# A change to a kernel

A Trainium2 kernel in raw Bass. Each change is traced through the code before it is run; then its result is given, and at the end why.

## The inputs

From the reference program:

~~~python
kernel_name = 'mk_audio_tower_d4_tok_audfeat256_r4_e63757'
~~~

The reference program's inputs, by name, type and shape:

~~~text
x: float32 [32, 256, 64]
L0_tok_w: float32 [5, 1, 64]
L0_tok_b: float32 [64]
L0_tok_gamma: float32 [64]
L0_tok_beta: float32 [64]
L0_tok_alpha: float32 [64]
L0_attn_W_alpha: float32 [64, 64]
L0_attn_W_beta: float32 [64, 64]
L0_attn_W_unary: float32 [64, 64]
L0_attn_b_unary: float32 [64]
L0_attn_W_r: float32 [64, 64]
L0_ffn_router_w: float32 [8, 64]
L0_ffn_w1: float32 [8, 64, 64]
L0_ffn_b1: float32 [8, 64]
L0_ffn_w2: float32 [8, 64, 64]
L0_ffn_b2: float32 [8, 64]
L1_attn_W: float32 [64, 64]
L1_ffn_gamma: float32 [64]
L1_ffn_beta: float32 [64]
L1_ffn_Wr: float32 [64, 8]
L1_ffn_br: float32 [8]
L1_ffn_W1: float32 [8, 64, 128]
L1_ffn_b1: float32 [8, 128]
L1_ffn_W2: float32 [8, 128, 64]
L1_ffn_b2: float32 [8, 64]
L2_attn_ln_gamma: float32 [64]
L2_attn_ln_beta: float32 [64]
L2_attn_W_qkv: float32 [768, 64]
L2_attn_W_gate: float32 [256, 64]
L2_attn_b_gate: float32 [256]
L2_attn_W_final: float32 [64, 256]
L2_attn_b_final: float32 [64]
L2_ffn_w1s: float32 [255, 64]
L2_ffn_b1s: float32 [255]
L2_ffn_w2s: float32 [255, 64, 64]
L2_ffn_b2s: float32 [255, 64]
L3_attn_Q: float32 [8, 64, 64]
L3_attn_E: float32 [8, 64, 64]
L3_ffn_Wq_pk: float32 [64, 512]
L3_ffn_pk_keys: float32 [2, 64, 8, 32]
L3_ffn_Wq: float32 [64, 512]
L3_ffn_keys_table: float32 [32768, 64]
L3_ffn_values_table: float32 [32768, 64]
L3_ffn_Wo: float32 [512, 64]
~~~

## The kernel

This version passes the check below. Parts that the changes do not touch are left out, as marked.

~~~python
from contextlib import ExitStack
import numpy as np
import concourse.bass as bass
from concourse import mybir
ALU = mybir.AluOpType
# ... lines 6 to 11 stand in the diff
GS = 4
GROUPS = SEQS // GS
TOK = GS * T
FB = F + 1
EXPERTS = 8
H2, D2 = 8, 32
NODES = 255
TREE_DEPTH = 7
PER = 8
HEADS = 8
KEYS = 64
TOPK = 16
CHUNKS = KEYS * KEYS // 128
# ... lines 25 to 30 stand in the diff
    return {
        "ident": (128, 128), "mean128": (128, 128), "off_diag": (128, 128), "upper": (128, 128),
        "causal": (128, 128),
        "tok_w": (128, TAPS * F), "tok_b": (128, F), "tok_gamma": (128, F), "tok_beta": (128, F),
        "tok_alpha": (128, F),
        "wa": (F, F), "wb": (F, F), "wu": (FB, F), "wr": (F, F),
        "m0_router": (FB, EXPERTS), "m0_w1": (FB, EXPERTS * F), "m0_w2": (128, EXPERTS * F),
# ... lines 38 to 48 left out
def lay_out(inp):
# ... lines 50 to 86 left out
    pack = np.zeros((128, sum(c for _, c in cols.values())), f)
    at = 0
    for name, (nr, nc_) in cols.items():
        assert d[name].shape == (nr, nc_), (name, d[name].shape)
        pack[:nr, at:at + nc_] = d[name]
        at += nc_
    x = np.concatenate([np.zeros((SEQS, 1, F), f), inp["x"], np.zeros((SEQS, 2, F), f)], 1)
    win = np.stack([x[:, k:k + 2 * T:2, :] for k in range(TAPS)], 2)
# ... lines 95 to 101 stand in the diff
        for p in range(2):
            head[h, p * DK:(p + 1) * DK, 64 + p * KEYS:64 + (p + 1) * KEYS] = inp["L3_ffn_pk_keys"][p, :, h, :].T
        head[h, :, 192:256] = inp["L3_ffn_Wq"][:, h * F:(h + 1) * F]
        head[h, :, 256:320] = inp["L3_ffn_Wo"][h * F:(h + 1) * F, :]
    table = np.concatenate([inp["L3_ffn_keys_table"], inp["L3_ffn_values_table"]], 1)
    table = table.reshape(HEADS, CHUNKS, 128, 2 * F).transpose(0, 2, 1, 3).reshape(HEADS, 128, CHUNKS * 2 * F)
    sel = np.zeros((2, KEYS, CHUNKS, 2, KEYS), f)
    for c in range(CHUNKS):
# ... lines 110 to 116 stand in the diff
class Memory:
    pass
def spread(ap, axis, n):
    ap = ap.unsqueeze(axis)
    shape = list(ap.shape)
    shape[axis] = n
    return ap.to_broadcast(shape)
def chain_of(eng, sem):
    count = [0]
    def link(ins):
        count[0] += 1
        ins.then_inc(sem, 1)
        eng.wait_ge(sem, count[0])
    return link
class Norm:
    def __init__(self, m, name, src, dst, turned, bank=0, eps=LN_EPS):
        self.m, self.src, self.dst, self.turned, self.bank, self.eps = m, src, dst, turned, bank, eps
        self.var, self.std = m.sem(f"{name}_var"), m.sem(f"{name}_std")
        if turned is not None:
            self.normed, self.inps, self.ready = (m.sem(f"{name}_{x}") for x in ("normed", "turned_in_psum", "turned"))
    def dve_normalize(self, v, link):
# ... lines 138 to 144 left out
        v.tensor_scalar(m.var[:], m.moments[:, :, 1], self.eps, None, ALU.add).then_inc(self.var, 1)
# ... lines 146 to 159 left out
    def act_copy(self, a):
        a.wait_ge(self.inps, 1)
        a.copy(self.turned[0:F, :], self.m.ps[0:F, self.bank, :]).then_inc(self.ready, 1)
def layer0_tokens(nc, m, g):
    loaded, parts, sums, var, std, own = (m.sem("tok_" + x) for x in (
        "window_loaded", "partial_moments", "moments_in_psum", "var", "std", "dve"))
    with nc.Block() as block:
        @block.sync
        def _(sp):
            sp.dma_start(m.window[:].rearrange("p b k -> p (b k)"), m.dram["win"][g]).then_inc(loaded, 16)
        @block.vector
        def _(v):
            link = chain_of(v, own)
            v.wait_ge(loaded, 16)
# ... lines 174 to 184 left out
            v.tensor_tensor(m.small[:, GS:2 * GS], m.small[:, GS:2 * GS], m.moments[:, :, 1], ALU.add).then_inc(parts, 1)
# ... lines 186 to 189 left out
            v.tensor_scalar(m.var[:], m.var[:], TOK_EPS, None, ALU.add).then_inc(var, 1)
# ... lines 191 to 201 left out
        def _(pe):
            pe.wait_ge(parts, 1)
            pe.matmul(m.ps[:, 0, 0:2 * GS], m.w["mean128"], m.small[:, 0:2 * GS], start=True, stop=True).then_inc(sums, 1)
        @block.scalar
        def _(a):
            a.wait_ge(var, 1)
            a.activation(m.std[:], m.var[:], ACT.Sqrt).then_inc(std, 1)
def layer0_attention(nc, m, g):
    norm = Norm(m, "l0a", m.h, m.n, m.nT)
    proj, copied, scored, masked, mixed, mixed_sb, out, own = (m.sem("l0a_" + x) for x in (
        "projected", "projections_copied", "scores", "scores_masked", "mixed", "mixed_copied", "out", "dve"))
    aT, bT = m.big[0:F, 0, :], m.big[0:F, 1, :]
    un, sT, mixT = m.big[:, 2, 0:GS * F], m.big[:, 3, :], m.big[0:F, 4, :]
    with nc.Block() as block:
        @block.tensor
        def _(pe):
# ... lines 218 to 225 left out
            for b in range(GS):
                at = slice(b * T, (b + 1) * T)
# ... lines 228 to 230 left out
            for b in range(GS):
                at = slice(b * T, (b + 1) * T)
# ... lines 233 to 239 left out
        def _(a):
            norm.act_root(a)
            norm.act_copy(a)
            a.wait_ge(proj, 1)
            a.copy(aT, m.ps[0:F, 1, :]).then_inc(copied, 1)
            a.copy(bT, m.ps[0:F, 2, :]).then_inc(copied, 1)
            a.wait_ge(mixed, 1)
            a.copy(mixT, m.ps[0:F, 5, :]).then_inc(mixed_sb, 1)
        @block.vector
        def _(v):
# ... lines 250 to 260 left out
def mixture(nc, m, which):
# ... lines 262 to 267 left out
    logits, shifted, exped, hidden, acted, out, folded, own = (m.sem(f"{name}_{x}") for x in (
# ... lines 269 to 272 left out
    with nc.Block() as block:
        @block.tensor
        def _(pe):
# ... lines 276 to 294 left out
        def _(a):
            if which:
                first.act_root(a)
            norm.act_root(a)
            norm.act_copy(a)
            a.wait_ge(shifted, 1)
            a.activation(tmp, tmp, ACT.Exp).then_inc(exped, 1)
            for u in range(units):
                a.wait_ge(hidden, u + 1)
                a.activation(act[:, u, :], m.ps[:, 2 + u % 2, :], ACT.Gelu).then_inc(acted, 1)
# ... lines 305 to 342 left out
    proj, copied, scored, maxed, exped, turned, turned_sb, out, own = (m.sem("l1a_" + x) for x in (
        "projected", "projection_copied", "scores", "max", "exp", "probs_turned", "probs_copied", "out", "dve"))
    xT, p, pT = m.big[0:F, 0, :], m.big[:, 1, :], m.big[:, 2, :]
    mx, total = m.small[:, 0:GS], m.small[:, GS:2 * GS]
    scale = F ** -0.5
# ... lines 348 to 394 left out
def layer2_attention(nc, m, g):
    norm = Norm(m, "l2a", m.h, m.n, m.nT, bank=0)
    norm2 = Norm(m, "l2a_own", m.n, m.n2, m.mT, bank=1)
    proj, copied, gated, scored, maxed, exped, vready, mixed, ogated, out, own = (m.sem("l2a_" + x) for x in (
        "projected", "projections_copied", "gate_tanh", "scores", "max", "exp", "values_scaled", "mixed", "gated",
        "out", "dve"))
    qT, kT, gT, og = m.big[:, 0:2, :], m.big[:, 2:4, :], m.big[:, 4:6, :], m.big[:, 6:8, :]
    scale = D2 ** -0.5
    pr = m.probs
    mx, total, rinv = (m.small[:, 16 * i:16 * (i + 1)] for i in range(3))
    with nc.Block() as block:
# ... lines 406 to 449 left out
        def _(a):
# ... lines 451 to 457 left out
            for pair in range(2):
                a.wait_ge(maxed, pair + 1)
                for i in range(16):
                    r, b, s = i // 4, i // 2 % 2, i % 2
                    a.activation(pr[:, pair, r, b, s, :], m.ps[:, 4 * pair + r, (i % 4) * T:(i % 4 + 1) * T], ACT.Exp,
                                 bias=m.l2max[:, pair, i:i + 1], scale=scale,
                                 accum_out=m.l2sum[:, pair, i:i + 1]).then_inc(exped, 1)
        @block.vector
        def _(v):
# ... lines 467 to 485 left out
            for pair in range(2):
                v.wait_ge(exped, 16 * (pair + 1))
                link(v.reciprocal(rinv, m.l2sum[:, pair, :]))
                for b in range(2):
                    vals = m.values[:, 2 * pair + b, :].rearrange("p (s r d) -> p s r d", s=2, r=4)
# ... lines 491 to 499 left out
def layer2_tree(nc, m, g):
    norm = Norm(m, "l2t", m.h, m.n, m.nT)
    scored, absed, acted, product, weighted, summed, own = (m.sem("l2t_" + x) for x in (
        "scores", "abs", "gelu", "products", "weighted", "summed", "dve"))
    right, ind, gate = m.tree[:, 0], m.tree[:, 1], m.tree[:, 2]
    scores = m.ps[:, 0:2, :].rearrange("p k (b n) -> p (k b) n", b=2)
    steps = [(b, c) for b in range(GS) for c in range((NODES + 1) // PER // 2)]
    with nc.Block() as block:
        @block.tensor
        def _(pe):
# ... lines 510 to 515 left out
            for i, (b, c) in enumerate(steps):
                if i >= 3:
                    pe.wait_ge(weighted, i - 2)
                for k in range(2):
                    n = min(PER, NODES - (2 * c + k) * PER) * F
                    at = (2 * c + k) * PER * F
# ... lines 522 to 525 left out
        def _(a):
            norm.act_root(a)
            norm.act_copy(a)
            a.wait_ge(scored, 1)
            a.activation(gate, scores, ACT.Abs).then_inc(absed, 1)
            a.wait_ge(absed, 1)
            a.activation(gate, gate, ACT.Gelu).then_inc(acted, 1)
        @block.vector
        def _(v):
# ... lines 535 to 546 left out
            for i, (b, c) in enumerate(steps):
# ... lines 548 to 551 left out
                v.tensor_tensor(m.weighted[:, i % 3, 0:n, :],
                                m.ps[:, 2 + 2 * (i % 3):4 + 2 * (i % 3), :].rearrange("p k (n f) -> p (k n) f", f=F)[:, 0:n, :],
                                spread(gate[:, b, 2 * c * PER:2 * c * PER + n], 2, F), ALU.mult).then_inc(weighted, 1)
# ... lines 555 to 560 left out
        def _(pool):
            for i, (b, c) in enumerate(steps):
                n = min(2 * PER, NODES - 2 * c * PER)
                pool.wait_ge(weighted, i + 1)
                if c:
                    pool.wait_ge(summed, i)
                    pool.tensor_tensor(m.summed[:, b, 0:n, :], m.summed[:, b, 0:n, :], m.weighted[:, i % 3, 0:n, :],
                                       ALU.add).then_inc(summed, 1)
                else:
                    pool.tensor_copy(m.summed[:, b], m.weighted[:, i % 3]).then_inc(summed, 1)
def layer3_attention(nc, m, g):
    norm = Norm(m, "l3a", m.h, m.n, m.nT)
    proj, copied, evals, ecopied, omega, masked, out, own = (m.sem("l3a_" + x) for x in (
        "queries", "queries_copied", "values", "values_copied", "omega", "omega_masked", "out", "dve"))
    qT = m.big
    with nc.Block() as block:
        @block.tensor
        def _(pe):
# ... lines 579 to 584 left out
            pe.wait_ge(copied, HEADS)
            for b in range(GS):
                nb = m.nT[0:F, b * T:(b + 1) * T]
                if b >= 1:
                    pe.wait_ge(ecopied, b)
                pe.matmul(m.ps[:, 3, :], nb, m.w["a3_e"], start=True, stop=True).then_inc(evals, 1)
                for half in range(2):
                    i = 2 * b + half
                    if i >= 2:
                        pe.wait_ge(masked, i - 1)
# ... lines 595 to 597 left out
                for half in range(2):
                    pe.wait_ge(masked, 2 * b + half + 1)
# ... lines 600 to 605 left out
        def _(a):
            norm.act_root(a)
            norm.act_copy(a)
            for h in range(HEADS):
                a.wait_ge(proj, h + 1)
                a.copy(qT[0:F, h, :], m.ps[0:F, 1 + h % 2, :]).then_inc(copied, 1)
            for b in range(GS):
                a.wait_ge(evals, b + 1)
                if b >= 2:
                    a.wait_ge(out, b - 1)
                a.copy(m.evals[:, b % 2, :], m.ps[:, 3, :]).then_inc(ecopied, 1)
        @block.vector
        def _(v):
            link = chain_of(v, own)
            norm.dve_normalize(v, link).then_inc(norm.normed, 1)
            for b in range(GS):
                for half in range(2):
                    v.wait_ge(omega, 2 * b + half + 1)
                    if b >= 1:
                        v.wait_ge(out, b)
                    v.tensor_tensor(m.omega[:, half, :].rearrange("p (k t) -> p k t", t=T),
                                    m.ps[:, 4 + half, :].rearrange("p (k t) -> p k t", t=T),
                                    spread(m.w["upper"], 1, 4), ALU.mult).then_inc(masked, 1)
            v.wait_ge(out, GS)
            link(v.tensor_tensor(m.h[:], m.h[:], m.ps[:, 6, 0:GS * F].rearrange("p (b f) -> p b f", b=GS), ALU.add))
def layer3_input(nc, m, g):
    norm = Norm(m, "l3i", m.h, m.n, m.nT)
    own, kept = m.sem("l3i_dve"), m.sem("l3i_kept")
    with nc.Block() as block:
        @block.tensor
        def _(pe):
            norm.pe_turn(pe)
        @block.scalar
        def _(a):
            norm.act_root(a)
            a.wait_ge(norm.inps, 1)
            a.copy(m.nT_all[:, bass.ts(g, TOK)], m.ps[0:F, 0, :]).then_inc(kept, 1)
            a.wait_ge(kept, 1)
        @block.vector
        def _(v):
            link = chain_of(v, own)
            norm.dve_normalize(v, link).then_inc(norm.normed, 1)
# ... lines 648 to 824 stand in the diff
        sems = {}
        def sem(name):
# ... lines 827 to 838 stand in the diff
        m.h_all = sb(ctx, "h_all", [128, SEQS * F])
        m.nT_all = sb(ctx, "nT_all", [F, SEQS * T])
        m.big = sb(ctx, "big", [128, 8, TOK])
        cols = pack_columns()
        m.packed = sb(ctx, "packed", [128, sum(c for _, c in cols.values())])
        m.w, at = {}, 0
        for name, (nr, n) in cols.items():
            m.w[name] = m.packed[0:nr, at:at + n]
            at += n
        with ExitStack() as phase:
# ... lines 849 to 863 left out
            m.values = sb(phase, "values", [128, GS, H2 * D2])
# ... lines 865 to 874 left out
            loaded = sem("weights_loaded")
            with nc.Block() as block:
                @block.sync
                def _(sp):
                    sp.dma_start(m.packed[:], pack).then_inc(loaded, 16)
                    sp.dma_start(m.tree_w2[:], tree_w2).then_inc(loaded, 16)
                    sp.wait_ge(loaded, 32)
                @block.vector
                def _(v):
                    v.memset(m.nT[F:FB, :], 1.0)
                    v.memset(m.mT[F:FB, :], 1.0)
                    v.memset(m.ones[:], 1.0)
            with nc.Fori(0, groups) as g:
                for layer in layers:
                    layer(nc, m, g)
                layer3_input(nc, m, g)
                nc.all_engine_barrier(sems_to_clear=used())
# ... lines 892 to 914 stand in the diff
                m.outw = sb(phase, "outw", [128, GS, F])
                loaded = sem("selectors_loaded")
                with nc.Block() as block:
                    @block.sync
# ... lines 919 to 929 stand in the diff
            def _(sp):
                n = groups * GS
                sp.dma_start(out[0:n].rearrange("b t f -> t b f"), m.h_all[:, 0:n * F].rearrange("t (b f) -> t b f", f=F)).then_inc(stored, 16)
                sp.wait_ge(stored, 16)
def kernel(**inputs):
    import concourse.bacc as bacc
# ... lines 936 to 942 stand in the diff
    return r.results[0]["out_dram"]
~~~

## The check

Each version is built for the chip and then run in the instruction-level simulator with its race detector on. The run must end, and the outputs must be finite and agree with the reference within bounds. A version can fail by a data race, a semaphore race, a deadlock, NaN or inf, wrong values, a read of memory that it has not written, or a refusal by the build. The simulator fills memory that was never written with NaN and refuses most reads of bytes that still belong to an earlier tile.

## Change 1, to the kernel above

~~~diff
--- before.py
+++ after.py
@@ -6,6 +6,7 @@
 ACT = mybir.ActivationFunctionType
 AX = mybir.AxisListType
 F32 = mybir.dt.float32
+F16 = mybir.dt.float16
 SEQS, T_IN, F = 32, 256, 64
 T = T_IN // 2
 TAPS = 5
@@ -25,6 +26,10 @@
 DK = 32
 BANKS = 8
 LOWEST = -3.0e38
+PIECE = 8
+SHIFT = 40.0
+EXP_ZERO = -87.3
+SCORE_MIN = -30000.0
 LN_EPS = 1e-5
 TOK_EPS = 1e-3
 def pack_columns():
@@ -95,7 +100,7 @@
     win = win.reshape(GROUPS, GS, T, TAPS * F).transpose(0, 2, 1, 3)
     tree_w2 = np.concatenate([inp["L2_ffn_w2s"].transpose(1, 0, 2).reshape(F, -1),
                               inp["L2_ffn_b2s"].reshape(1, -1)], 0)
-    head = np.zeros((HEADS, F, 320), f)
+    head = np.zeros((HEADS + 1, F, 320), f)
     wq_pk = inp["L3_ffn_Wq_pk"].reshape(F, 2, HEADS, DK)
     for h in range(HEADS):
         head[h, :, 0:64] = wq_pk[:, :, h, :].reshape(F, 64)
@@ -110,7 +115,7 @@
         for j in range(2):
             sel[0, :, c, j, :] = np.eye(KEYS)
             sel[1, 2 * c + j, c, j, :] = 1
-    sel = sel.reshape(128, CHUNKS * 128)
+    sel = sel.reshape(128, CHUNKS * 128).astype(np.float16)
     arrays = {"pack": pack, "win": win.reshape(GROUPS, T, GS * TAPS * F), "tree_w2": tree_w2, "head": head,
               "table": table, "sel": sel}
     return {k: np.ascontiguousarray(v) for k, v in arrays.items()}
@@ -648,177 +653,427 @@
             link(v.tensor_copy(m.h_all[:, bass.ts(g, GS * F)], m.h[:].rearrange("p b f -> p (b f)")))
 LAYERS = [layer0_tokens, layer0_attention, layer0_mixture, layer1_attention, layer1_mixture,
           layer2_attention, layer2_tree, layer3_attention]
-def load_head(nc, m, h):
-    loaded = m.sem("head_loaded")
+def stairs():
+    return [(0, 1, 16), (1, 1, 8), (2, 2, 5), (4, 4, 3), (8, 8, 1)]
+class Memory3:
+    NAMES = ("weights_loaded", "input", "query_in_psum", "query", "attn_query", "scores_in_psum", "scores", "best16",
+             "exp16", "factor", "scores_shifted", "scores_turned", "factor_spread", "high", "low", "factor_copied",
+             "sum", "exp", "weights", "product", "kv", "kv_turned", "values", "masked", "attn_max", "attn_exp",
+             "probs_turned", "probs_copied", "mixed", "mixed_copied", "out", "out_added", "dve", "output_weights")
+    def __init__(self, m, groups, heads):
+        self.m, self.groups, self.heads = m, groups, heads
+        self.s = {n: m.sem("pk_" + n) for n in self.NAMES}
+        self.links = 0
+    def pe_queries(self, pe, k):
+        m, s = self.m, self.s
+        pe.wait_ge(s["weights_loaded"], 16 * k)
+        pe.wait_ge(s["input"], k)
+        if k > 1 or m.backs:
+            pe.wait_ge(s["values"], k)
+            pe.wait_ge(s["masked"], k)
+        pe.matmul(m.ps[0:F, 6, :], m.front[:, 0:64], m.x[:], start=True, stop=True)
+        pe.matmul(m.ps[0:F, 7, :], m.front[:, 192:256], m.x[:], start=True, stop=True).then_inc(s["query_in_psum"], 1)
+    def pe_scores(self, pe, k):
+        m, s = self.m, self.s
+        pe.wait_ge(s["query"], k)
+        for b in range(GS):
+            last = pe.matmul(m.ps[:, 6, b * 128:(b + 1) * 128], m.qT[:, b * T:(b + 1) * T], m.front[:, 64:192],
+                             start=True, stop=True)
+        last.then_inc(s["scores_in_psum"], 1)
+    def pe_turn_scores(self, pe, k):
+        m, s = self.m, self.s
+        pe.wait_ge(s["scores_shifted"], k)
+        for b in range(GS):
+            at = slice(b * T, (b + 1) * T)
+            last = pe.transpose(m.ps[:, 6, at], m.sc[:, at], m.w["ident"])
+        last.then_inc(s["scores_turned"], 1)
+        pe.wait_ge(s["factor"], k)
+        if m.backs:
+            pe.wait_ge(s["out_added"], k)
+        else:
+            pe.wait_ge(s["attn_query"], k)
+        for b in range(GS):
+            at = slice(b * T, (b + 1) * T)
+            last = pe.matmul(m.ps[:, 7, at], m.factor[:, b:b + 1].to_broadcast([128, 128]), m.w["ident"],
+                             start=True, stop=True)
+        last.then_inc(s["factor_spread"], 1)
+    def pe_sum(self, pe, u, c):
+        m, s = self.m, self.s
+        n = u * CHUNKS + c
+        if n >= 4:
+            pe.wait_ge(s["weights"], n - 3)
+        if u == 1 and c == 0:
+            pe.wait_ge(s["high"], 1)
+            pe.wait_ge(s["low"], 1)
+        sel = m.sel[:, c * 128:(c + 1) * 128]
+        pe.matmul(m.ps[:, c % 4, :], sel, m.high[:, u, :], start=True, stop=False)
+        pe.matmul(m.ps[:, c % 4, :], sel, m.low[:, u, :], start=False, stop=True).then_inc(s["sum"], 1)
+    def pe_product(self, pe, u, c):
+        m, s = self.m, self.s
+        if u == 0 and c % PIECE == 0:
+            loaded = m.table_loaded[c // PIECE]
+            pe.wait_ge(loaded, 16)
+            pe.sem_clear(loaded)
+        pe.wait_ge(s["weights"], u * CHUNKS + c + 1)
+        if u == 1 and c == 0:
+            pe.wait_ge(s["kv"], 1)
+        pe.matmul(m.ps[:, 4 + u, :], m.table[:, c * 128:(c + 1) * 128], m.wts[:, (u * CHUNKS + c) % 3, :],
+                  start=c == 0, stop=c == CHUNKS - 1).then_inc(s["product"], 1)
+    def pe_attention_scores(self, pe, k, q):
+        m, s = self.m, self.s
+        pe.wait_ge(s["kv"], k)
+        if k > 1:
+            pe.wait_ge(s["high"], k - 1)
+            pe.wait_ge(s["low"], k - 1)
+            pe.wait_ge(s["factor_copied"], k - 1)
+        for b in range(GS):
+            at = slice(b * T, (b + 1) * T)
+            pe.transpose(m.ps[:, 6, at], m.kvT[:, at], m.w["ident"])
+            last = pe.matmul(m.ps[:, 7, at], m.aT[:, q, at], m.kvT[0:F, at], start=True, stop=True)
+        last.then_inc(s["kv_turned"], 1)
+    def pe_turn_probs(self, pe, k):
+        m, s = self.m, self.s
+        pe.wait_ge(s["attn_exp"], GS * k)
+        if m.fronts:
+            pe.wait_ge(s["attn_query"], k)
+        for b in range(GS):
+            at = slice(b * T, (b + 1) * T)
+            last = pe.transpose(m.ps[:, 7, at], m.probs3[:, at], m.w["ident"])
+        last.then_inc(s["probs_turned"], 1)
+    def pe_mix(self, pe, k):
+        m, s = self.m, self.s
+        pe.wait_ge(s["probs_copied"], k)
+        for b in range(GS):
+            at = slice(b * T, (b + 1) * T)
+            last = pe.matmul(m.ps[0:F, 7, at], m.vals[:, b, :], m.probsT[:, at], start=True, stop=True)
+        last.then_inc(s["mixed"], 1)
+    def pe_out(self, pe, k, q):
+        m, s = self.m, self.s
+        pe.wait_ge(s["mixed_copied"], k)
+        for b in range(GS):
+            last = pe.matmul(m.ps[:, 7, b * F:(b + 1) * F], m.mixT[:, b * T:(b + 1) * T], m.wo[:, q, :],
+                             start=True, stop=True)
+        last.then_inc(s["out"], 1)
+    def act_input(self, a, k, group):
+        m, s = self.m, self.s
+        if k > 1:
+            a.wait_ge(s["query_in_psum"], k - 1)
+        a.copy(m.x[:], m.nT_all[:, bass.ts(group, TOK)]).then_inc(s["input"], 1)
+    def act_queries(self, a, k, q):
+        m, s = self.m, self.s
+        a.wait_ge(s["query_in_psum"], k)
+        a.copy(m.qT[:], m.ps[0:F, 6, :]).then_inc(s["query"], 1)
+        a.copy(m.aT[:, q, :], m.ps[0:F, 7, :]).then_inc(s["attn_query"], 1)
+    def act_scores(self, a, k):
+        m, s = self.m, self.s
+        a.wait_ge(s["scores_in_psum"], k)
+        a.copy(m.sc[:], m.ps[:, 6, :]).then_inc(s["scores"], 1)
+    def act_exp16(self, a, k):
+        m, s = self.m, self.s
+        a.wait_ge(s["best16"], k)
+        a.activation(m.e16[:], m.v16[:], ACT.Exp)
+        a.activation(m.efloor[:], m.floor[:], ACT.Exp, bias=m.shift[:, 1:2]).then_inc(s["exp16"], 1)
+    def act_high(self, a, k, q):
+        m, s = self.m, self.s
+        a.wait_ge(s["scores_turned"], k)
+        a.copy(m.high[:, q, :], m.ps[:, 6, :]).then_inc(s["high"], 1)
+    def act_exp(self, a, u, c):
+        m, s = self.m, self.s
+        n = u * CHUNKS + c
+        a.wait_ge(s["sum"], n + 1)
+        if n >= 3:
+            a.wait_ge(s["weights"], n - 2)
+        a.activation(m.exps[:, n % 3, :], m.ps[:, c % 4, :], ACT.Exp, bias=m.shift[:, 0:1]).then_inc(s["exp"], 1)
+    def act_attention(self, a, k):
+        m, s = self.m, self.s
+        a.wait_ge(s["attn_max"], k)
+        for b in range(GS):
+            at = slice(b * T, (b + 1) * T)
+            a.activation(m.probs3[:, at], m.msk[:, at], ACT.Exp, bias=m.amax[:, b:b + 1], scale=F ** -0.5,
+                         accum_out=m.asum[:, b:b + 1]).then_inc(s["attn_exp"], 1)
+    def act_probs(self, a, k):
+        m, s = self.m, self.s
+        a.wait_ge(s["probs_turned"], k)
+        a.copy(m.probsT[:], m.ps[:, 7, :]).then_inc(s["probs_copied"], 1)
+    def act_mixed(self, a, k):
+        m, s = self.m, self.s
+        a.wait_ge(s["mixed"], k)
+        a.copy(m.mixT[:], m.ps[0:F, 7, :]).then_inc(s["mixed_copied"], 1)
+    def link(self, v, ins):
+        self.links += 1
+        ins.then_inc(self.s["dve"], 1)
+        v.wait_ge(self.s["dve"], self.links)
+    def dve_weights(self, v, u, c):
+        m, s = self.m, self.s
+        n = u * CHUNKS + c
+        v.wait_ge(s["exp"], n + 1)
+        if n >= 3:
+            v.wait_ge(s["product"], n - 2)
+        v.scalar_tensor_tensor(m.wts[:, n % 3, :], m.ps[:, c % 4, :], 0.0, m.exps[:, n % 3, :], ALU.is_ge,
+                               ALU.mult).then_inc(s["weights"], 1)
+    def scores_by_half(self):
+        return self.m.sc[:].rearrange("p (i k) -> p i k", k=KEYS)
+    def dve_first8(self, v, k, half):
+        m, s = self.m, self.s
+        v.wait_ge(s["scores"], k)
+        for i in range(half * GS, (half + 1) * GS):
+            last = v.max(m.top[:, i, 0:8], self.scores_by_half()[:, i, :])
+        self.link(v, last)
+    def dve_strike8(self, v, half):
+        m = self.m
+        for i in range(half * GS, (half + 1) * GS):
+            last = v.match_replace(out=m.rest[:, i, :], in_to_replace=m.top[:, i, 0:8],
+                                   in_values=self.scores_by_half()[:, i, :], imm_value=LOWEST)
+        self.link(v, last)
+    def dve_second8(self, v, half):
+        m = self.m
+        for i in range(half * GS, (half + 1) * GS):
+            last = v.max(m.top[:, i, 8:16], m.rest[:, i, :])
+        self.link(v, last)
+    def dve_candidates(self, v):
+        m = self.m
+        self.link(v, v.tensor_tensor(m.topd[:], m.top[:], m.top[:, :, 0:1].to_broadcast([128, 2 * GS, TOPK]), ALU.subtract))
+        pairs = m.topd[:].rearrange("p (b s) r -> p b s r", s=2)
+        at = 0
+        for a0, na, nb in stairs():
+            last = v.tensor_tensor(m.cand[:, :, at:at + na * nb].rearrange("p b (x y) -> p b x y", x=na),
+                                   spread(pairs[:, :, 0, a0:a0 + na], 3, nb), spread(pairs[:, :, 1, 0:nb], 2, na), ALU.add)
+            at += na * nb
+        self.link(v, last)
+    def dve_best16(self, v, part):
+        m = self.m
+        for b in range(GS):
+            if part == 0:
+                last = v.max(m.v16[:, b, 0:8], m.cand[:, b, :])
+            elif part == 1:
+                last = v.match_replace(out=m.cand2[:, b, :], in_to_replace=m.v16[:, b, 0:8], in_values=m.cand[:, b, :],
+                                       imm_value=LOWEST)
+            else:
+                last = v.max(m.v16[:, b, 8:16], m.cand2[:, b, :])
+        self.link(v, last)
+    def dve_floor(self, v, k):
+        m, s = self.m, self.s
+        self.link(v, v.tensor_scalar(m.floor[:], m.v16[:, :, TOPK - 1], 1.0 + 2.0 ** -19, -2.0 ** -22, ALU.mult, ALU.add))
+        v.tensor_scalar(m.floor[:], m.floor[:], EXP_ZERO, None, ALU.max).then_inc(s["best16"], 1)
+        v.wait_ge(s["best16"], k)
+    def dve_shift_scores(self, v, k):
+        m, s = self.m, self.s
+        byhalf = self.scores_by_half()
+        self.link(v, v.tensor_tensor(byhalf, byhalf, m.top[:, :, 0:1].to_broadcast([128, 2 * GS, KEYS]), ALU.subtract))
+        second = m.sc[:].rearrange("p (b s k) -> p b s k", s=2, k=KEYS)[:, :, 1, :]
+        self.link(v, v.tensor_tensor(second, second, spread(m.floor[:], 2, KEYS), ALU.subtract))
+        v.tensor_scalar(m.sc[:], m.sc[:], SCORE_MIN, None, ALU.max).then_inc(s["scores_shifted"], 1)
+    def dve_factor(self, v, k):
+        m, s = self.m, self.s
+        v.wait_ge(s["exp16"], k)
+        self.link(v, v.tensor_reduce(m.sum16[:], m.e16[:], AX.X, ALU.add))
+        self.link(v, v.reciprocal(m.sum16[:], m.sum16[:]))
+        v.tensor_tensor(m.factor[:], m.sum16[:], m.efloor[:], ALU.mult).then_inc(s["factor"], 1)
+    def dve_low(self, v, k, q):
+        m, s = self.m, self.s
+        v.wait_ge(s["high"], k)
+        v.tensor_tensor(m.low[:, q, :], m.ps[:, 6, :], m.high[:, q, :], ALU.subtract).then_inc(s["low"], 1)
+    def dve_factor_copy(self, v, k, q):
+        m, s = self.m, self.s
+        v.wait_ge(s["factor_spread"], k)
+        v.tensor_copy(m.factorT[:, q, :], m.ps[:, 7, :]).then_inc(s["factor_copied"], 1)
+    def dve_kv(self, v, k, q):
+        m, s = self.m, self.s
+        if k > 1:
+            v.wait_ge(s["product"], CHUNKS * (k - 1))
+        v.tensor_tensor(m.kvT[:], m.ps[:, 4 + q, :], m.factorT[:, q, :], ALU.mult).then_inc(s["kv"], 1)
+    def dve_values(self, v, k):
+        m, s = self.m, self.s
+        v.wait_ge(s["kv_turned"], k)
+        v.tensor_copy(m.vals[:], m.ps[:, 6, :].rearrange("p (b c) -> p b c", b=GS)[:, :, F:2 * F]).then_inc(s["values"], 1)
+        v.tensor_tensor(m.msk[:].rearrange("p (b t) -> p b t", b=GS), m.ps[:, 7, :].rearrange("p (b t) -> p b t", b=GS),
+                        spread(m.w["causal"], 1, GS), ALU.add).then_inc(s["masked"], 1)
+    def dve_attention_max(self, v, k):
+        m, s = self.m, self.s
+        v.wait_ge(s["masked"], k)
+        self.link(v, v.tensor_reduce(m.amax[:], m.msk[:].rearrange("p (b t) -> p b t", b=GS), AX.X, ALU.max))
+        v.tensor_scalar(m.amax[:], m.amax[:], -F ** -0.5, None, ALU.mult).then_inc(s["attn_max"], 1)
+    def dve_out(self, v, k, group):
+        m, s = self.m, self.s
+        v.wait_ge(s["attn_exp"], GS * k)
+        self.link(v, v.reciprocal(m.arec[:], m.asum[:]))
+        v.wait_ge(s["out"], k)
+        v.tensor_tensor(m.outw[:], m.ps[:, 7, 0:GS * F].rearrange("p (b f) -> p b f", b=GS),
+                        spread(m.arec[:], 2, F), ALU.mult).then_inc(s["out_added"], 1)
+        v.wait_ge(s["out_added"], k)
+        state = m.h_all[:, bass.ts(group, GS * F)]
+        self.link(v, v.tensor_tensor(state, state, m.outw[:].rearrange("p b f -> p (b f)"), ALU.add))
+def first_front(nc, m, lay):
+    m.fronts, m.backs = True, False
+    lay.links = 0
+    s = lay.s
     with nc.Block() as block:
         @block.sync
         def _(sp):
-            sp.dma_start(m.table[:], m.dram["table"][h]).then_inc(loaded, 16)
-            sp.dma_start(m.head[:], m.dram["head"][h]).then_inc(loaded, 16)
-            sp.wait_ge(loaded, 32)
-def stairs():
-    return [(0, 1, 16), (1, 1, 8), (2, 2, 5), (4, 4, 3), (8, 8, 1)]
-def memory_and_attention(nc, m, g):
-    names = ("input", "query_in_psum", "query", "scores_in_psum", "scores", "best", "threshold", "exp16", "limits",
-             "scores_turned", "scores_copied", "spread_in_psum", "sum", "exp", "weights", "table_product", "kv",
-             "kv_turned", "values", "attn_scores", "attn_max", "attn_exp", "probs_turned", "probs_copied", "mixed",
-             "mixed_copied", "out")
-    s = {n: m.sem("pk_" + n) for n in names}
-    own = m.sem("pk_dve")
-    wq_pk, keys, wq, wo = m.head[:, 0:64], m.head[:, 64:192], m.head[:, 192:256], m.head[:, 256:320]
-    x, qT, aT = m.big[0:F, 0, :], m.big[0:F, 1, :], m.big[0:F, 2, :]
-    sc, scT, kvT = m.big[:, 3, :], m.big[:, 4, :], m.big[:, 5, :]
-    probs, probsT, mixT = m.big[:, 6, :], m.big[:, 7, :], m.big[0:F, 3, :]
-    floor, rinv = m.floor[:, 0, :], m.floor[:, 1, :]
-    cand = m.cand
-    scb = sc.rearrange("p (b s k) -> p b s k", b=GS, s=2)
-    v16, top = m.v16, m.top
-    scale = F ** -0.5
-    with nc.Block() as block:
+            sp.dma_start(m.front[:], m.dram["head"][0, :, 0:256]).then_inc(s["weights_loaded"], 16)
+            sp.wait_ge(s["weights_loaded"], 16)
+            for i in range(CHUNKS // PIECE):
+                at = slice(i * PIECE * 128, (i + 1) * PIECE * 128)
+                sp.dma_start(m.table[:, at], m.dram["table"][0, :, at]).then_inc(m.table_loaded[i], 16)
         @block.tensor
         def _(pe):
-            pe.wait_ge(s["input"], 1)
-            pe.matmul(m.ps[0:F, 0, :], wq_pk, x, start=True, stop=True)
-            pe.matmul(m.ps[0:F, 1, :], wq, x, start=True, stop=True).then_inc(s["query_in_psum"], 1)
-            pe.wait_ge(s["query"], 2)
-            for b in range(GS):
-                last = pe.matmul(m.ps[:, 2, b * 128:(b + 1) * 128], qT[:, b * T:(b + 1) * T], keys, start=True, stop=True)
-            last.then_inc(s["scores_in_psum"], 1)
-            pe.wait_ge(s["limits"], 1)
-            for b in range(GS):
-                at = slice(b * T, (b + 1) * T)
-                last = pe.transpose(m.ps[:, 3, at], sc[:, at], m.w["ident"])
-            last.then_inc(s["scores_turned"], 1)
-            for b in range(GS):
-                at = slice(b * T, (b + 1) * T)
-                for i in range(2):
-                    last = pe.matmul(m.ps[:, i, at], m.limit[:, i, b:b + 1].to_broadcast([128, 128]), m.w["ident"],
-                                     start=True, stop=True)
-            last.then_inc(s["spread_in_psum"], 1)
-            pe.wait_ge(s["scores_copied"], 3)
-            for c in range(CHUNKS + 2):
-                if c < CHUNKS:
-                    if c >= 4:
-                        pe.wait_ge(s["weights"], c - 3)
-                    pe.matmul(m.ps[:, 4 + c % 4, :], m.sel[:, c * 128:(c + 1) * 128], scT, start=True, stop=True).then_inc(s["sum"], 1)
-                if c >= 2:
-                    k = c - 2
-                    pe.wait_ge(s["weights"], k + 1)
-                    pe.matmul(m.ps[:, 2, :], m.table[:, k * 128:(k + 1) * 128], m.wts[:, k % 3, :], start=k == 0,
-                              stop=k == CHUNKS - 1).then_inc(s["table_product"], 1)
-            pe.wait_ge(s["kv"], 1)
-            for b in range(GS):
-                at = slice(b * T, (b + 1) * T)
-                pe.transpose(m.ps[:, 0, at], kvT[:, at], m.w["ident"])
-                last = pe.matmul(m.ps[:, 1, at], aT[:, at], kvT[0:F, at], start=True, stop=True)
-            last.then_inc(s["attn_scores"], 1)
-            for b in range(GS):
-                at = slice(b * T, (b + 1) * T)
-                pe.wait_ge(s["attn_exp"], b + 1)
-                last = pe.transpose(m.ps[:, 3, at], probs[:, at], m.w["ident"])
-            last.then_inc(s["probs_turned"], 1)
-            pe.wait_ge(s["probs_copied"], 1)
-            pe.wait_ge(s["values"], 1)
-            for b in range(GS):
-                at = slice(b * T, (b + 1) * T)
-                last = pe.matmul(m.ps[0:F, 4, at], m.vals[:, b, :], probsT[:, at], start=True, stop=True)
-            last.then_inc(s["mixed"], 1)
-            pe.wait_ge(s["mixed_copied"], 1)
-            for b in range(GS):
-                last = pe.matmul(m.ps[:, 5, b * F:(b + 1) * F], mixT[:, b * T:(b + 1) * T], wo, start=True, stop=True)
-            last.then_inc(s["out"], 1)
+            lay.pe_queries(pe, 1)
+            lay.pe_scores(pe, 1)
+            lay.pe_turn_scores(pe, 1)
         @block.scalar
         def _(a):
-            a.copy(x, m.nT_all[:, bass.ts(g, TOK)]).then_inc(s["input"], 1)
-            a.wait_ge(s["query_in_psum"], 1)
-            a.copy(qT, m.ps[0:F, 0, :]).then_inc(s["query"], 1)
-            a.copy(aT, m.ps[0:F, 1, :]).then_inc(s["query"], 1)
-            a.wait_ge(s["scores_in_psum"], 1)
-            a.copy(sc, m.ps[:, 2, :]).then_inc(s["scores"], 1)
-            a.wait_ge(s["threshold"], 1)
-            a.activation(m.e16[:], m.d16[:], ACT.Exp).then_inc(s["exp16"], 1)
-            a.wait_ge(s["scores_turned"], 1)
-            a.copy(scT, m.ps[:, 3, :]).then_inc(s["scores_copied"], 1)
-            for c in range(CHUNKS):
-                a.wait_ge(s["sum"], c + 1)
-                if c >= 3:
-                    a.wait_ge(s["weights"], c - 2)
-                a.activation(m.exps[:, c % 3, :], m.ps[:, 4 + c % 4, :], ACT.Exp).then_inc(s["exp"], 1)
-            a.wait_ge(s["attn_max"], 1)
-            for b in range(GS):
-                at = slice(b * T, (b + 1) * T)
-                a.activation(probs[:, at], m.msk[:, at], ACT.Exp, bias=m.amax[:, b:b + 1], scale=scale,
-                             accum_out=m.asum[:, b:b + 1]).then_inc(s["attn_exp"], 1)
-            a.wait_ge(s["probs_turned"], 1)
-            a.copy(probsT, m.ps[:, 3, :]).then_inc(s["probs_copied"], 1)
-            a.wait_ge(s["mixed"], 1)
-            a.copy(mixT, m.ps[0:F, 4, :]).then_inc(s["mixed_copied"], 1)
+            lay.act_input(a, 1, 0)
+            lay.act_queries(a, 1, 0)
+            lay.act_scores(a, 1)
+            lay.act_exp16(a, 1)
+            lay.act_high(a, 1, 0)
         @block.vector
         def _(v):
-            link = chain_of(v, own)
-            v.wait_ge(s["scores"], 1)
-            for i in range(2 * GS):
-                last = v.max(top[:, i, 0:8], scb[:, i // 2, i % 2, :])
-            link(last)
-            for i in range(2 * GS):
-                last = v.match_replace(out=m.rest[:, i, :], in_to_replace=top[:, i, 0:8], in_values=scb[:, i // 2, i % 2, :],
-                                       imm_value=LOWEST)
-            link(last)
-            for i in range(2 * GS):
-                last = v.max(top[:, i, 8:16], m.rest[:, i, :])
-            link(last)
-            at = 0
-            for a0, na, nb in stairs():
-                for b in range(GS):
-                    last = v.tensor_tensor(cand[:, b, at:at + na * nb].rearrange("p (x y) -> p x y", x=na),
-                                           spread(top[:, 2 * b, a0:a0 + na], 2, nb),
-                                           spread(top[:, 2 * b + 1, 0:nb], 1, na), ALU.add)
-                at += na * nb
-            link(last)
-            for b in range(GS):
-                last = v.max(v16[:, b, 0:8], cand[:, b, :])
-            link(last)
-            for b in range(GS):
-                last = v.match_replace(out=m.cand2[:, b, :], in_to_replace=v16[:, b, 0:8], in_values=cand[:, b, :],
-                                       imm_value=LOWEST)
-            link(last)
-            for b in range(GS):
-                last = v.max(v16[:, b, 8:16], m.cand2[:, b, :])
-            link(last)
-            v.tensor_tensor(m.d16[:], v16[:], v16[:, :, 0:1].to_broadcast([128, GS, TOPK]), ALU.subtract).then_inc(s["threshold"], 1)
-            v.wait_ge(s["threshold"], 1)
-            link(v.tensor_tensor(scb[:, :, 1, :], scb[:, :, 1, :], v16[:, :, 0:1].to_broadcast([128, GS, KEYS]), ALU.subtract))
-            link(v.scalar_tensor_tensor(m.mag[:], top[:, :, 0], -1.0, top[:, :, 0], ALU.mult, ALU.max))
-            link(v.tensor_reduce(m.mag2[:], m.mag[:].rearrange("p (b s) -> p b s", s=2), AX.X, ALU.add))
-            link(v.scalar_tensor_tensor(m.limit[:, 0, :], m.mag2[:], -2.0 ** -20, m.d16[:, :, TOPK - 1], ALU.mult, ALU.add))
-            v.wait_ge(s["exp16"], 1)
-            link(v.tensor_reduce(m.mag2[:], m.e16[:], AX.X, ALU.add))
-            v.reciprocal(m.limit[:, 1, :], m.mag2[:]).then_inc(s["limits"], 1)
-            v.wait_ge(s["spread_in_psum"], 1)
-            v.tensor_copy(floor, m.ps[:, 0, :]).then_inc(s["scores_copied"], 1)
-            v.tensor_copy(rinv, m.ps[:, 1, :]).then_inc(s["scores_copied"], 1)
-            v.wait_ge(s["scores_copied"], 3)
-            for c in range(CHUNKS):
-                v.wait_ge(s["exp"], c + 1)
-                if c >= 3:
-                    v.wait_ge(s["table_product"], c - 2)
-                link(v.tensor_tensor(m.wts[:, c % 3, :], m.ps[:, 4 + c % 4, :], floor, ALU.is_ge))
-                v.tensor_tensor(m.wts[:, c % 3, :], m.wts[:, c % 3, :], m.exps[:, c % 3, :], ALU.mult).then_inc(s["weights"], 1)
-            v.wait_ge(s["table_product"], CHUNKS)
-            v.tensor_tensor(kvT, m.ps[:, 2, :], rinv, ALU.mult).then_inc(s["kv"], 1)
-            v.wait_ge(s["attn_scores"], 1)
-            v.tensor_copy(m.vals[:], m.ps[:, 0, :].rearrange("p (b c) -> p b c", b=GS)[:, :, F:2 * F]).then_inc(s["values"], 1)
-            link(v.tensor_tensor(m.msk[:].rearrange("p (b t) -> p b t", b=GS), m.ps[:, 1, :].rearrange("p (b t) -> p b t", b=GS),
-                                 spread(m.w["causal"], 1, GS), ALU.add))
-            link(v.tensor_reduce(m.amax[:], m.msk[:].rearrange("p (b t) -> p b t", b=GS), AX.X, ALU.max))
-            v.tensor_scalar(m.amax[:], m.amax[:], -scale, None, ALU.mult).then_inc(s["attn_max"], 1)
-            v.wait_ge(s["attn_exp"], GS)
-            link(v.reciprocal(m.arec[:], m.asum[:]))
-            v.wait_ge(s["out"], 1)
-            link(v.tensor_tensor(m.outw[:], m.ps[:, 5, 0:GS * F].rearrange("p (b f) -> p b f", b=GS),
-                                 spread(m.arec[:], 2, F), ALU.mult))
-            state = m.h_all[:, bass.ts(g, GS * F)]
-            link(v.tensor_tensor(state, state, m.outw[:].rearrange("p b f -> p (b f)"), ALU.add))
+            v.memset(m.ps[:, 5, :], 0.0)
+            v.memset(m.factorT[:, 1, :], 0.0)
+            v.memset(m.aT[:, 1, :], 0.0)
+            v.memset(m.wo[:, 1, :], 0.0)
+            for half in range(2):
+                lay.dve_first8(v, 1, half)
+                lay.dve_strike8(v, half)
+                lay.dve_second8(v, half)
+            lay.dve_candidates(v)
+            for part in range(3):
+                lay.dve_best16(v, part)
+            lay.dve_floor(v, 1)
+            lay.dve_shift_scores(v, 1)
+            lay.dve_factor(v, 1)
+            lay.dve_low(v, 1, 0)
+            lay.dve_factor_copy(v, 1, 0)
+def two_units(nc, m, lay, j):
+    m.fronts, m.backs = True, True
+    lay.links = 0
+    s = lay.s
+    groups, heads = lay.groups, lay.heads
+    with nc.Block() as block:
+        @block.sync
+        def _(sp):
+            for u in range(2):
+                k = u + 1
+                if k > 1:
+                    sp.wait_ge(s["scores_in_psum"], k - 1)
+                sp.dma_start(m.front[:], m.dram["head"][(j * 2 + (u + 1)) // groups, :, 0:256]).then_inc(s["weights_loaded"], 16)
+                if k > 1:
+                    sp.wait_ge(s["out"], 1)
+                sp.dma_start(m.wo[:, u, :], m.dram["head"][(j * 2 + u) // groups, :, 256:320]).then_inc(s["output_weights"], 16)
+            for i in range(CHUNKS // PIECE):
+                at = slice(i * PIECE * 128, (i + 1) * PIECE * 128)
+                sp.wait_ge(s["product"], CHUNKS + (i + 1) * PIECE)
+                sp.dma_start(m.table[:, at], m.dram["table"][(j * 2 + 2) // groups % heads, :, at]).then_inc(m.table_loaded[i], 16)
+        @block.tensor
+        def _(pe):
+            for u in range(2):
+                k = u + 1
+                for c in range(CHUNKS):
+                    lay.pe_sum(pe, u, c)
+                    if c >= 2:
+                        lay.pe_product(pe, u, c - 2)
+                    elif u == 1:
+                        lay.pe_product(pe, 0, CHUNKS - 2 + c)
+                    if c == 4:
+                        lay.pe_attention_scores(pe, k, 1 - u)
+                    if c == 7:
+                        lay.pe_queries(pe, k)
+                    if c == 10:
+                        lay.pe_scores(pe, k)
+                    if c == 12:
+                        lay.pe_turn_probs(pe, k)
+                    if c == 15:
+                        lay.pe_mix(pe, k)
+                    if c == 18:
+                        lay.pe_out(pe, k, 1 - u)
+                    if c == 27:
+                        lay.pe_turn_scores(pe, k)
+            for c in range(CHUNKS - 2, CHUNKS):
+                lay.pe_product(pe, 1, c)
+            pe.wait_ge(s["output_weights"], 32)
+        @block.scalar
+        def _(a):
+            for u in range(2):
+                k = u + 1
+                for c in range(CHUNKS):
+                    lay.act_exp(a, u, c)
+                    if c == 0:
+                        lay.act_input(a, k, (j * 2 + (u + 1)) % groups)
+                    if c == 8:
+                        lay.act_queries(a, k, 1 - u)
+                    if c == 9:
+                        lay.act_attention(a, k)
+                    if c == 11:
+                        lay.act_scores(a, k)
+                    if c == 13:
+                        lay.act_probs(a, k)
+                    if c == 16:
+                        lay.act_mixed(a, k)
+                    if c == 24:
+                        lay.act_exp16(a, k)
+                    if c == 28:
+                        lay.act_high(a, k, 1 - u)
+        @block.vector
+        def _(v):
+            for u in range(2):
+                k = u + 1
+                for c in range(CHUNKS):
+                    lay.dve_weights(v, u, c)
+                    if c == 2:
+                        lay.dve_kv(v, k, 1 - u)
+                    if c == 5:
+                        lay.dve_values(v, k)
+                    if c == 6:
+                        lay.dve_attention_max(v, k)
+                    if c in (12, 13):
+                        lay.dve_first8(v, k, c - 12)
+                    if c in (14, 15):
+                        lay.dve_strike8(v, c - 14)
+                    if c in (16, 17):
+                        lay.dve_second8(v, c - 16)
+                    if c == 18:
+                        lay.dve_candidates(v)
+                    if c == 19:
+                        lay.dve_out(v, k, (j * 2 + (u + groups - 1)) % groups)
+                    if c in (20, 21, 22):
+                        lay.dve_best16(v, c - 20)
+                    if c == 23:
+                        lay.dve_floor(v, k)
+                    if c == 24:
+                        lay.dve_shift_scores(v, k)
+                    if c == 25:
+                        lay.dve_factor(v, k)
+                    if c == 29:
+                        lay.dve_low(v, k, 1 - u)
+                    if c == 30:
+                        lay.dve_factor_copy(v, k, 1 - u)
+def last_back(nc, m, lay):
+    m.fronts, m.backs = False, True
+    lay.links = 0
+    with nc.Block() as block:
+        @block.sync
+        def _(sp):
+            for loaded in m.table_loaded:
+                sp.wait_ge(loaded, 16)
+        @block.tensor
+        def _(pe):
+            lay.pe_attention_scores(pe, 1, 1)
+            lay.pe_turn_probs(pe, 1)
+            pe.wait_ge(lay.s["values"], 1)
+            lay.pe_mix(pe, 1)
+            lay.pe_out(pe, 1, 1)
+        @block.scalar
+        def _(a):
+            lay.act_attention(a, 1)
+            lay.act_probs(a, 1)
+            lay.act_mixed(a, 1)
+        @block.vector
+        def _(v):
+            lay.dve_kv(v, 1, 1)
+            lay.dve_values(v, 1)
+            lay.dve_attention_max(v, 1)
+            lay.dve_out(v, 1, lay.groups - 1)
 def audio_tower(nc, win, pack, tree_w2, head, table, sel, out, layers=LAYERS, last=True, groups=GROUPS, heads=HEADS):
     with ExitStack() as ctx:
         m = Memory()
@@ -827,12 +1082,13 @@
             if name not in sems:
                 sems[name] = ctx.enter_context(nc.semaphore(name))
             return sems[name]
-        def sb(where, name, shape):
-            return where.enter_context(nc.sbuf_tensor(name, shape, F32))
+        def sb(where, name, shape, dtype=F32):
+            return where.enter_context(nc.sbuf_tensor(name, shape, dtype))
         def used():
             nums = [x.num for x in sems.values()]
             assert max(nums) - min(nums) + 1 == len(nums)
             return range(min(nums), max(nums) + 1)
+        m.table_loaded = [ctx.enter_context(nc.semaphore(f"table_piece_{i}_loaded")) for i in range(CHUNKS // PIECE)]
         m.sem = sem
         m.dram = {"win": win, "table": table, "head": head}
         m.ps = ctx.enter_context(nc.psum_tensor("ps", [128, BANKS, 512], F32))
@@ -892,23 +1148,36 @@
         if last:
             with ExitStack() as phase:
                 m.table = sb(phase, "table", [128, CHUNKS * 2 * F])
-                m.head = sb(phase, "head", [F, 320])
-                m.sel = sb(phase, "sel", [128, CHUNKS * 128])
+                m.front = sb(phase, "front", [F, 256])
+                m.wo = sb(phase, "wo", [F, 2, F])
+                m.sel = sb(phase, "sel", [128, CHUNKS * 128], F16)
+                m.x = sb(phase, "x", [F, TOK])
+                m.qT = sb(phase, "qT", [F, TOK])
+                m.aT = sb(phase, "aT", [F, 2, TOK])
+                m.sc = sb(phase, "sc", [128, TOK])
                 m.top = sb(phase, "top", [128, 2 * GS, TOPK])
+                m.topd = sb(phase, "topd", [128, 2 * GS, TOPK])
                 m.rest = sb(phase, "rest", [128, 2 * GS, KEYS])
                 m.cand = sb(phase, "cand", [128, GS, 54])
                 m.cand2 = sb(phase, "cand2", [128, GS, 54])
                 m.v16 = sb(phase, "v16", [128, GS, TOPK])
-                m.d16 = sb(phase, "d16", [128, GS, TOPK])
                 m.e16 = sb(phase, "e16", [128, GS, TOPK])
-                m.mag = sb(phase, "mag", [128, 2 * GS])
-                m.mag2 = sb(phase, "mag2", [128, GS])
-                m.limit = sb(phase, "limit", [128, 2, GS])
-                m.floor = sb(phase, "floor", [128, 2, TOK])
+                m.floor = sb(phase, "floor", [128, GS])
+                m.efloor = sb(phase, "efloor", [128, GS])
+                m.sum16 = sb(phase, "sum16", [128, GS])
+                m.factor = sb(phase, "factor", [128, GS])
+                m.factorT = sb(phase, "factorT", [128, 2, TOK])
+                m.high = sb(phase, "high", [128, 2, TOK], F16)
+                m.low = sb(phase, "low", [128, 2, TOK], F16)
+                m.shift = sb(phase, "shift", [128, 2])
                 m.exps = sb(phase, "exps", [128, 3, TOK])
                 m.wts = sb(phase, "wts", [128, 3, TOK])
+                m.kvT = sb(phase, "kvT", [128, TOK])
                 m.vals = sb(phase, "vals", [128, GS, F])
                 m.msk = sb(phase, "msk", [128, TOK])
+                m.probs3 = sb(phase, "probs3", [128, TOK])
+                m.probsT = sb(phase, "probsT", [128, TOK])
+                m.mixT = sb(phase, "mixT", [F, TOK])
                 m.amax = sb(phase, "amax", [128, GS])
                 m.asum = sb(phase, "asum", [128, GS])
                 m.arec = sb(phase, "arec", [128, GS])
@@ -919,11 +1188,17 @@
                     def _(sp):
                         sp.dma_start(m.sel[:], sel).then_inc(loaded, 16)
                         sp.wait_ge(loaded, 16)
-                with nc.Fori(0, heads) as h:
-                    load_head(nc, m, h)
-                    with nc.Fori(0, groups) as g:
-                        memory_and_attention(nc, m, g)
-                        nc.all_engine_barrier(sems_to_clear=used())
+                    @block.vector
+                    def _(v):
+                        v.memset(m.shift[:, 0:1], -SHIFT)
+                        v.memset(m.shift[:, 1:2], SHIFT)
+                lay = Memory3(m, groups, heads)
+                first_front(nc, m, lay)
+                nc.all_engine_barrier(sems_to_clear=used())
+                with nc.Fori(0, heads * groups // 2) as j:
+                    two_units(nc, m, lay, j)
+                    nc.all_engine_barrier(sems_to_clear=used())
+                last_back(nc, m, lay)
         stored = sem("stored")
         with nc.Block() as block:
             @block.sync
@@ -936,7 +1211,7 @@
     from concourse.bass_utils import run_bass_kernel_spmd
     arrays = lay_out({k: np.asarray(v) for k, v in inputs.items()})
     nc = bacc.Bacc("TRN2", target_bir_lowering=False, num_devices=1)
-    args = {k: nc.dram_tensor(k + "_dram", a.shape, F32, kind="ExternalInput").ap() for k, a in arrays.items()}
+    args = {k: nc.dram_tensor(k + "_dram", a.shape, mybir.dt.from_np(a.dtype), kind="ExternalInput").ap() for k, a in arrays.items()}
     out = nc.dram_tensor("out_dram", (SEQS, T, F), F32, kind="ExternalOutput").ap()
     audio_tower(nc, **args, out=out)
     r = run_bass_kernel_spmd(nc, [{k + "_dram": a for k, a in arrays.items()}], core_ids=[0])
~~~

### Trace

1. Hunks in order.
- Constants: `F16`, `PIECE = 8`, `SHIFT`, `EXP_ZERO`, `SCORE_MIN`.
- `lay_out`: `head` gets a ninth row; `sel` becomes float16.
- `load_head` and `memory_and_attention` go. `Memory3`, `first_front`, `two_units` and `last_back` arrive. Banks 0-3 hold sums, 4/5 table products, 6/7 the rest. There are 34 `pk_` semaphores.
- `sb` takes a dtype; four `table_loaded` semaphores sit outside `sems`.
- Phase buffers change: `front`, `wo`, `aT`, `high`, `low` and `factorT` among them. `shift` is memset.
- The driver becomes one front, 32 trips of two units, one back. DRAM dtypes come from numpy.

2. Numbers: CHUNKS = 32, four table pieces, 64 units. Unit n = 2j+u runs sums and products, the front of n+1 and the back of n-1. Both units of a trip share head 2j//8. At j=31, u=1 `front` takes row 64//8 = 8, which is the padded row. The table index 8 % 8 = 0 is in bounds. The group `(j*2 + (u + groups - 1)) % groups` is 7 for n=0 and 0 for n=1, as the back needs.

3. Dummy back at j=0, u=0: it reads bank 5, `factorT[:,1]`, `aT[:,1]` and `wo[:,1]`. `first_front` sets all four to 0.0, so the product is 0, the masked scores are finite and group 7 gains 0. No NaN comes from it.

4. Ring in `two_units`. `pe_sum` n=4 waits weights>=1, so bank 0 has been read by exp 0 and weights 0. `act_exp` n=3 waits weights>=1 for `exps` slot 0. `dve_weights` n=3 waits product>=1 for `wts` slot 0. At n=63, weights waits product>=61, which is product index 60, also slot 0. Bank c%4 continues across units because 32 is a multiple of 4. The ring is sound.

5. Banks 4/5. At u=1, `dve_kv` waits product>=32 and reads bank 4. Product(1,0) writes bank 5 only after `kv`>=1, whose reader was bank 5. Bank 4 is next written a trip later, after the barrier.

6. Banks 6/7 in one unit. Attention scores (c=4) are read by `dve_values`; `pe_queries` (c=7) waits `values` and `masked`. ACT copies 6, then 7; scores wait `query` before writing 6, and turned probs wait `attn_query` before writing 7. Mix waits `probs_copied`, out waits `mixed_copied`, the factor spread waits `out_added`. Turned scores wait `scores_shifted`, later than ACT's copy. At k=2 attention waits `high`, `low` and `factor_copied`. ACT's `high` read and DVE's `low` read of bank 6 are chained by `high`. No collision is left.

7. Could waits close a cycle? At c=24 ACT does exp 24, then waits `best16`; DVE gives it at c=23. DVE at c=25 needs exp 25, which ACT issues after exp16. PE at c=27 needs `scores_shifted` and `factor` (DVE c=24, 25), and sums 24-26 are already issued. DVE c=29 needs `high` (ACT c=28), which needs sum 28, issued by PE after turning. PE u=1 c=0 waits `low`>=1; DVE at c=29 needs only sum 29, already issued. c=9, 13, 16 and 19 resolve likewise. No deadlock.

8. Buffer reuse. `aT[:,1-u]` is rewritten after `query_in_psum`, which follows PE's attention reads; `matmul`s complete in program order by the Trainium skill's TensorE page. `sc` is rewritten after ACT saw `scores_turned`; `vals` after DVE saw `out`; `asum` after the reciprocal; `e16` after `dve_factor`; `kvT` after `kv_turned`. `front` for u=1 waits scores_in_psum>=1. DVE dependent pairs pass through `link` or a wait.

9. Table pieces. PE waits 16, then clears. SP refills piece i only at product>=32+8(i+1), later than both the clear and the last read of that piece. The next wait is in the next trip or in `last_back`. These semaphores lie outside `used()`, so DMAs may cross the barrier.

10. Do increments reach cleared semaphores? `weights_loaded` is waited at 32 and `output_weights` at 32 before the barrier. DVE's trailing `factor_copied` is an engine increment; the passing kernel's unwaited `memset(m.ones)` at a Block end already relies on the Block to finish engine work. How Block does so is not printed.

11. `wo`. At u=0 SP writes `wo[:,0]` with `output_weights`. At u=1 `pe_out(pe, 2, 0)` reads it, yet `output_weights` is waited only after all products. What orders it? SP issues the u=1 `front` load after it on the same queue, and PE waits weights_loaded>=32 at c=7, before `pe_out` at c=18. The Trainium skill's DMA page says completion is not FIFO per issuing engine, so queue order is no proof. It also says each engine's increment lands after every earlier write of that engine. Both loads cover 64 partitions, so k=16 for both, on the same engines. The increments of `front` therefore cover the `wo` bytes on the chip. Whether the race detector credits this indirect order is not shown. This stays open.

12. `wo[:,1]`: the write waits out>=1, after the u=0 read. The next reader is a trip later or in `last_back`, behind the 32 wait.

13. Values. With shifted s1, s2 and floor f, the sum is s1+s2-f, kept when >=0. `exps` is exp(sum-40), at most exp(47.3); `factor` is exp(f+40)/sum16, so the product is exp(s1+s2)/sum16. The clamp -30000 fits float16. High plus low carry about 22 bits; the slack |f|·2^-19 + 2^-22 exceeds that rounding. Candidates number 16+8+10+12+8 = 54.

14. Legality. `sel`, `high` and `low` are all fp16 in the matmul. The DVE writes of fp16 go to SBUF, and each DVE instruction has at most one PSUM input. Candidate patterns have three free dims. `first_front` memsets PSUM in fp32. `sel` halves to 8 KiB, paying for much of the growth.

15. Weighing: ring, banks, slots, indices, clears and arithmetic close. The riskiest access is PE's read of `wo[:,0]` at u=1, closed only by weights_loaded>=32 through the same engines' strongly ordered increments. A pass is the likelier forecast; if it fails, a data race on `wo` would be met first.

Verdict before the run: it passes the check (chance of passing: 63 in 100).

### Result

The version passed the check.

## Why change 1 passed

A near version failed with a data race:

~~~text
RaceCondition: Single-core race (core 0)
READ(wo) without proper synchronization with prior op WRITE(wo) that updates pk_output_weights to 32, but this READ only waited on pk_output_weights >= 0. The prior op is SDMA packets on HWDGE queue of SP (qSPDynamicHW) engines 0,1,2,3,4,5,6,7,8,9,10,11,12,13,14,15 (#19 on engine 0).
Prior Instruction I-2075 :  SP DMACopy out=[dt.float32@wo_set+64:[[128, 64], [1, 64]], R64[SP_bcreg0_lo:SP_bcreg0_hi]] in=[dt.float32@head_dram_set:R[SP_tmp_2073][[320, 64], [1, 64]], R64[SP_bcreg0_lo:SP_bcreg0_hi]] queue=qSPDynamicHW mode=Copy oob_is_err=True cce_op=AluOpType.bypass single_packet=False ant_dge_precooked=False  update:S[pk_output_weights]+=16
[cut]
~~~

From that version to this one:

~~~diff
--- before.py
+++ after.py
@@ -959,4 +959,6 @@
                     sp.wait_ge(s["scores_in_psum"], k - 1)
                 sp.dma_start(m.front[:], m.dram["head"][(j * 2 + (u + 1)) // groups, :, 0:256]).then_inc(s["weights_loaded"], 16)
+                if k > 1:
+                    sp.wait_ge(s["out"], 1)
                 sp.dma_start(m.wo[:, u, :], m.dram["head"][(j * 2 + u) // groups, :, 256:320]).then_inc(s["output_weights"], 16)
             for i in range(CHUNKS // PIECE):
~~~

`m.wo` has two halves. In unit u=0, `lay.pe_out(pe, k, 1 - u)` reads `m.wo[:, 1, :]` at c=18. In the same trip SP writes that half for u=1 with `sp.dma_start(m.wo[:, u, :], ...)`. SP's earlier gate for u=1 is `sp.wait_ge(s["scores_in_psum"], k - 1)`, met by scores issued at c=10, eight steps before the read. So without a further wait the new output weights could replace the old ones before they are read.

The line that keeps it right is `sp.wait_ge(s["out"], 1)`, under `if k > 1:`. `out` is incremented by the last matmul of `pe_out`, and matmuls complete in program order, so at 1 the u=0 read is finished.

The near version lacks only those lines. Its message names the write to `wo_set+64`, element offset 64, which is half 1, raising `pk_output_weights` to 32, and a read that waited for 0. The reading instruction is cut; it is likely the u=0 `pe_out`, since no wait there concerns the second load. The deciding rule is from the code and the message: a buffer that PE reads may be reloaded by a DMA only after a semaphore or a barrier shows its last reader done.

The next reader of half 1 comes a trip later or in `last_back`, behind `pe.wait_ge(s["output_weights"], 32)`.

The trace in hindsight. The forecast was right. Step 12 decided it: "the write waits out>=1, after the u=0 read" is exactly the order that the near version lacked. Step 15 ranked the other half, `wo[:,0]`, as riskiest.



Step 11's doubt is settled for the simulator: it accepts the read of `wo[:,0]` behind weights_loaded>=32. For the chip, step 11 rests on the DMA page's strongly ordered increments and k=16 for both loads; not run. Step 10 rested on an unprinted Block exit, and the pass settles that for the checker only.

To carry over. When a change prefetches weights into a two-slot buffer inside a software pipeline, find the last read of the slot being overwritten and check that a barrier stands between the two or that the DMA issuer waits on a semaphore raised at or after that read, not on one raised earlier in the same unit.
